# Attention step order rearranged, with the evacuation, inversion and stack-load schedule, the padding of the routing buffers and an early Exp table load

A Trainium2 kernel in raw Bass, reviewed for correctness before it was run.

## The reference

~~~python
import numpy as np
import jax
import jax.numpy as jnp
def _softmax(x, axis=-1):
    return jax.nn.softmax(x, axis=axis)
def _gelu(x):
    return jax.nn.gelu(x, approximate=True)
def _silu(x):
    return jax.nn.silu(x)
def _sigmoid(x):
    return jax.nn.sigmoid(x)
def _layernorm(x, axis=-1, eps=1e-05):
    m = jnp.mean(x, axis=axis, keepdims=True)
    v = jnp.var(x, axis=axis, keepdims=True)
    return (x - m) / jnp.sqrt(v + eps)
def _scatter_add(tgt, idx, src, axis=0):
    return tgt.at[idx].add(src)
def _segment_sum(src, seg, n):
    return jax.ops.segment_sum(src, seg, n)
kernel_name = 'mk_seq_postln_d1_jaxref_r4_94fb8f'
def setup_inputs(seed: int=0):
    np.random.seed(seed)
    _w = jnp.asarray
    def _L0_attn_setup():
        import math
        import jax, jax.numpy as jnp
        import numpy as np
        N_EMBD = 256
        N_HEAD = 16
        NUM_BUCKETS = 32
        MAX_DISTANCE = 128
        def _relative_position_bucket(relative_position, num_buckets=NUM_BUCKETS, max_distance=MAX_DISTANCE):
            rp = -jnp.minimum(relative_position, 0)
            max_exact = num_buckets // 2
            is_small = rp < max_exact
            rp_large = max_exact + (jnp.log(rp.astype(jnp.float32) / max_exact + 1e-10) / math.log(max_distance / max_exact) * (num_buckets - max_exact)).astype(jnp.int32)
            rp_large = jnp.minimum(rp_large, num_buckets - 1)
            return jnp.where(is_small, rp, rp_large)
        key = jax.random.key(seed)
        ks = jax.random.split(key, 6)
        B, T, C = (4, 512, N_EMBD)
        s_in = 1.0 / math.sqrt(C)
        x = jax.random.normal(ks[0], (B, T, C), dtype=jnp.float32)
        W_attn = jax.random.normal(ks[1], (3 * C, C), dtype=jnp.float32) * s_in
        b_attn = jnp.zeros((3 * C,), dtype=jnp.float32)
        W_proj = jax.random.normal(ks[2], (C, C), dtype=jnp.float32) * s_in
        b_proj = jnp.zeros((C,), dtype=jnp.float32)
        rel_emb = jax.random.normal(ks[3], (NUM_BUCKETS, N_HEAD), dtype=jnp.float32) * 0.02
        return {'x': x, 'W_attn': W_attn, 'b_attn': b_attn, 'W_proj': W_proj, 'b_proj': b_proj, 'rel_emb': rel_emb}
    _L0_attn_in = _L0_attn_setup()
    def _L0_ffn_setup():
        import jax, jax.numpy as jnp
        import numpy as np
        D_MODEL = 256
        HIDDEN = 1024
        N_ROUTING = 2
        key = jax.random.key(seed)
        ks = jax.random.split(key, 10)
        s = 0.02
        x = jax.random.normal(ks[0], (4, 1024, D_MODEL), dtype=jnp.float32)
        gate_w = jax.random.normal(ks[1], (N_ROUTING, D_MODEL), dtype=jnp.float32) * s
        w1 = jax.random.normal(ks[2], (N_ROUTING, D_MODEL, HIDDEN), dtype=jnp.float32) * s
        b1 = jax.random.normal(ks[3], (N_ROUTING, HIDDEN), dtype=jnp.float32) * s
        w2 = jax.random.normal(ks[4], (N_ROUTING, HIDDEN, D_MODEL), dtype=jnp.float32) * s
        b2 = jax.random.normal(ks[5], (N_ROUTING, D_MODEL), dtype=jnp.float32) * s
        sw1 = jax.random.normal(ks[6], (D_MODEL, HIDDEN), dtype=jnp.float32) * s
        sb1 = jax.random.normal(ks[7], (HIDDEN,), dtype=jnp.float32) * s
        sw2 = jax.random.normal(ks[8], (HIDDEN, D_MODEL), dtype=jnp.float32) * s
        sb2 = jax.random.normal(ks[9], (D_MODEL,), dtype=jnp.float32) * s
        return {'x': x, 'gate_w': gate_w, 'w1': w1, 'b1': b1, 'w2': w2, 'b2': b2, 'sw1': sw1, 'sb1': sb1, 'sw2': sw2, 'sb2': sb2}
    _L0_ffn_in = _L0_ffn_setup()
    _d = {'L0_attn_x': _L0_attn_in['x'], 'L0_attn_W_attn': _L0_attn_in['W_attn'], 'L0_attn_b_attn': _L0_attn_in['b_attn'], 'L0_attn_W_proj': _L0_attn_in['W_proj'], 'L0_attn_b_proj': _L0_attn_in['b_proj'], 'L0_attn_rel_emb': _L0_attn_in['rel_emb'], 'L0_ffn_gate_w': _L0_ffn_in['gate_w'], 'L0_ffn_w1': _L0_ffn_in['w1'], 'L0_ffn_b1': _L0_ffn_in['b1'], 'L0_ffn_w2': _L0_ffn_in['w2'], 'L0_ffn_b2': _L0_ffn_in['b2'], 'L0_ffn_sw1': _L0_ffn_in['sw1'], 'L0_ffn_sb1': _L0_ffn_in['sb1'], 'L0_ffn_sw2': _L0_ffn_in['sw2'], 'L0_ffn_sb2': _L0_ffn_in['sb2']}
    _x0 = _d['L0_attn_x']
    _d['L0_attn_x'] = jax.random.normal(jax.random.fold_in(jax.random.key(seed), 1), (4, 1024, 256), dtype=_x0.dtype)
    del _x0
    return _d
def reference(L0_attn_x, L0_attn_W_attn, L0_attn_b_attn, L0_attn_W_proj, L0_attn_b_proj, L0_attn_rel_emb, L0_ffn_gate_w, L0_ffn_w1, L0_ffn_b1, L0_ffn_w2, L0_ffn_b2, L0_ffn_sw1, L0_ffn_sb1, L0_ffn_sw2, L0_ffn_sb2):
    def _L0_attn_ref(x, W_attn, b_attn, W_proj, b_proj, rel_emb):
        import math
        import jax, jax.numpy as jnp
        import numpy as np
        N_EMBD = 256
        N_HEAD = 16
        NUM_BUCKETS = 32
        MAX_DISTANCE = 128
        def _relative_position_bucket(relative_position, num_buckets=NUM_BUCKETS, max_distance=MAX_DISTANCE):
            rp = -jnp.minimum(relative_position, 0)
            max_exact = num_buckets // 2
            is_small = rp < max_exact
            rp_large = max_exact + (jnp.log(rp.astype(jnp.float32) / max_exact + 1e-10) / math.log(max_distance / max_exact) * (num_buckets - max_exact)).astype(jnp.int32)
            rp_large = jnp.minimum(rp_large, num_buckets - 1)
            return jnp.where(is_small, rp, rp_large)
        B, T, C = x.shape
        H = N_HEAD
        D = C // H
        qkv = x @ W_attn.T + b_attn
        q, k, v = jnp.split(qkv, 3, axis=-1)
        q = q.reshape(B, T, H, D).transpose(0, 2, 1, 3)
        k = k.reshape(B, T, H, D).transpose(0, 2, 1, 3)
        v = v.reshape(B, T, H, D).transpose(0, 2, 1, 3)
        pos = jnp.arange(T)
        rel_pos = pos[None, :] - pos[:, None]
        buckets = _relative_position_bucket(rel_pos)
        rel_bias = rel_emb[buckets]
        rel_bias = rel_bias.transpose(2, 0, 1)[None]
        att = jnp.einsum('bhqd,bhkd->bhqk', q, k) * (1.0 / math.sqrt(D))
        att = att + rel_bias
        causal = jnp.tril(jnp.ones((T, T), dtype=bool))
        att = jnp.where(causal[None, None], att, -jnp.inf)
        att = jax.nn.softmax(att, axis=-1)
        y = jnp.einsum('bhqk,bhkd->bhqd', att, v)
        y = y.transpose(0, 2, 1, 3).reshape(B, T, C)
        y = y @ W_proj.T + b_proj
        return y
    def _L0_ffn_ref(x, gate_w, w1, b1, w2, b2, sw1, sb1, sw2, sb2):
        import jax, jax.numpy as jnp
        import numpy as np
        D_MODEL = 256
        HIDDEN = 1024
        N_ROUTING = 2
        B, S, D = x.shape
        xf = x.reshape(-1, D)
        gate_scores = xf @ gate_w.T
        gate_probs = jax.nn.softmax(gate_scores, axis=-1)
        top1 = jnp.argmax(gate_probs, axis=-1)
        one_hot = jax.nn.one_hot(top1, N_ROUTING, dtype=xf.dtype)
        masked = xf[None, :, :] * one_hot.T[:, :, None]
        h = jax.nn.relu(jnp.einsum('end,edh->enh', masked, w1) + b1[:, None, :])
        expert_out = jnp.einsum('enh,ehd->end', h, w2) + b2[:, None, :]
        routing_output = expert_out.sum(axis=0)
        shared = jax.nn.relu(xf @ sw1 + sb1) @ sw2 + sb2
        return (routing_output + shared).reshape(B, S, D)
    x = L0_attn_x
    x = _layernorm(x + _L0_attn_ref(x, L0_attn_W_attn, L0_attn_b_attn, L0_attn_W_proj, L0_attn_b_proj, L0_attn_rel_emb), axis=-1)
    x = _layernorm(x + _L0_ffn_ref(x, L0_ffn_gate_w, L0_ffn_w1, L0_ffn_b1, L0_ffn_w2, L0_ffn_b2, L0_ffn_sw1, L0_ffn_sb1, L0_ffn_sw2, L0_ffn_sb2), axis=-1)
    return x
_drawn_inputs = setup_inputs
def setup_inputs(seed=0):
    import zlib
    import numpy as np
    out = dict(_drawn_inputs(seed))
    spreads = {'L0_attn_b_attn': (0.0, 0.1), 'L0_attn_b_proj': (0.0, 0.1)}
    factors = {'L0_attn_rel_emb': 25.859, 'L0_ffn_b1': 5.17, 'L0_ffn_sb1': 6.774, 'L0_ffn_sb2': 2.81}
    for name, (base, spread) in spreads.items():
        noise = np.random.default_rng([zlib.crc32(name.encode()), seed]).standard_normal(out[name].shape)
        drawn = base * np.exp(spread * noise) if base else spread * noise
        out[name] = jnp.asarray(drawn.astype(out[name].dtype))
    for name, factor in factors.items():
        out[name] = (out[name] * factor).astype(out[name].dtype)
    return out
~~~

## The kernel before

This version passed the check below.

Parts that the change does not touch are left out, as marked.

~~~python
from contextlib import ExitStack
import numpy as np
import concourse.bass as bass
from concourse import mybir
F32 = mybir.dt.float32
F32R = mybir.dt.float32r
I32 = mybir.dt.int32
BF16 = mybir.dt.bfloat16
ALU = mybir.AluOpType
ACT = mybir.ActivationFunctionType
AX = mybir.AxisListType
P = 128
B, T, C = 4, 1024, 256
H, D = 16, 16
HID = 1024
E = 2
KC = C // P
TT = 512
NB = TT // P
TILES = B * T // TT
TPB = T // TT
HC = HID // P
UH = 4
UNITS = H // UH
KB = T // P
BUCKETS = 32
WIN = 2 * P
NPART = 2
STACK = 3 * D
GUARD = 2
KROWS = STACK + GUARD
ROWS_H = 64
EPS = 1e-5
ROW = C + 8
SLOTS_D = B * T + TT
EXP_TILES = TILES + 1
MASKED = -1.0e30
EXP_TOP = 72.0
EXP_BOTTOM = 65.0
NORM_SLACK = 1.015
SELF_SLACK = 0.01
WHOLE = [[(half, j, 0, TT, 0) for j in range(KB) if P * j <= TT * half] for half in range(TPB)]
WIDE, MIDDLE, NARROW = ([(half, NB * half + i, P * i, TT - P * i, col) for half in range(TPB)]
                        for i, col in ((1, 0), (2, 0), (3, TT - P)))
STEPS = [[x] for x in WHOLE[0]] + [[WIDE[0], NARROW[0]]]
STEPS += [[MIDDLE[0], MIDDLE[1][:4] + (TT // 2,)]]
STEPS += [[x] for x in WHOLE[1]] + [[WIDE[1], NARROW[1]]]
NSTEP = len(STEPS)
HALF_END = [max(s for s in range(NSTEP) if any(x[0] == half for x in STEPS[s])) + 1 for half in range(TPB)]
HALF_START = [min(s for s in range(NSTEP) if any(x[0] == half for x in STEPS[s])) for half in range(TPB)]
def output_pieces():
    summed, out = set(), []
    for s, blocks in enumerate(STEPS):
        pieces = []
        for half, j, q, w, col in blocks:
            at = q
            while at < q + w:
                end = at + P
                while end < q + w and ((half, end) in summed) == ((half, at) in summed):
                    end += P
                last = s + 1 == HALF_END[half] and (half, j) == [x[:2] for x in blocks if x[0] == half][-1] and end == q + w
                fresh = at == q and not any(x[0] == half for x in summed)
                pieces.append((half, j, at, end - at, col + at - q, fresh, last))
                at = end
            summed |= {(half, x) for x in range(q, q + w, P)}
        out.append(pieces)
    return out
PIECES = output_pieces()
PAIRS = UH // 2
SLOTS = 3
PBUFS = 6
ST_DMAS = 10
SKEW = 16
AP_UNITS = 2
# ... lines 75 to 81 left out
NEAR_STEPS = [s for s in range(NSTEP) if near(STEPS[s])]
def bucket_rows():
# ... lines 84 to 88 left out
    bucket = np.where(rp < exact, rp, np.minimum(large, BUCKETS - 1))
    rows = np.zeros((BUCKETS, 3 * P), np.float32)
    rows[bucket, np.arange(3 * P)] += 1
    rows[BUCKETS - 1] -= 1
    return rows
def build(nc, x, w_attn, b_attn, w_proj, b_proj, rel_emb, gate_w, w1, b1, w2, b2, sw1, sb1, sw2, sb2,
          buckets, out):
    with ExitStack() as ctx:
        def sb(name, shape, dt=F32):
            return ctx.enter_context(nc.sbuf_tensor(name, shape, dt))
        def dram(name, shape, dt):
            return nc.dram_tensor(name, shape, dt, kind="Internal").ap()
# ... lines 101 to 110 left out
        slots = ctx.enter_context(nc.psum_tensor("slots", [P, SLOTS, 2, TT], F32))
        o_ps = ctx.enter_context(nc.psum_tensor("o_ps", [P, 2, TT], F32))
        xs_d = dram("xs_d", [SLOTS_D, ROW], F32)
        base_d = dram("base_d", [SLOTS_D, C], F32)
        pad_row = sb("pad_row", [P, ROW])
        TILE_BYTES = NB * ROW * 4
        work_at = region(nc, ctx, "work", 8 * TILE_BYTES)
        shared_at = region(nc, ctx, "shared", 8 * NB * C * 4)
        v_all = overlay(nc, "v_all", [P, B * KB, C], F32, work_at)
        rs_row = ctx.enter_context(nc.sbuf_tensor("rs_row", [P, KC, T], F32, side="right"))
# ... lines 121 to 127 left out
        with ExitStack() as held:
            bias_t = held.enter_context(nc.sbuf_tensor("bias_t", [P, H, WIN], F32))
            wide = held.enter_context(nc.sbuf_tensor("wide", [1, 1], I32))
            neg_guard = held.enter_context(nc.sbuf_tensor("neg_guard", [P, 1], F32))
            guard_fill = held.enter_context(nc.sbuf_tensor("guard_fill", [P, GUARD, P], F32R))
            k_st = held.enter_context(nc.sbuf_tensor("k_st", [P, 2, UH // 2, T], F32R))
            q_first = held.enter_context(nc.sbuf_tensor("q_first", [P, UH // 2, T], F32R))
            q_second = held.enter_context(nc.sbuf_tensor("q_second", [P, UH // 2, T], F32R))
            v_st = held.enter_context(nc.sbuf_tensor("v_st", [P, UNITS, KB, UH, 2 * D], F32))
            st_ld = [ctx.enter_context(nc.semaphore(f"st_ld{i}")) for i in range(2)]
            ready = Ready(nc, ctx)
            first = project_in(nc, ctx, ready, slots, o_ps, ident, wp_hi, wp_lo, bp_row, v_all, shared_at, y_at, bias_t, wide, neg_guard, guard_fill, qk_d, guard_d, pad_row, rs_at,
                               k_st, v_st, q_first, st_ld, x_tiles, w_attn, b_attn, w_proj, b_proj, rel_emb, buckets)
            exact = exact_maxima(nc, ctx, ready, slots, o_ps, ident, bias_t, wide, qk_d, guard_d, q_first, st_ld, shared_at)
            heads = attend(nc, ctx, ready, slots, o_ps, v_all, bias_t, neg_guard, y_t, qk_d, guard_d, k_st, v_st,
                           [q_first, q_second], st_ld, shared_at, shared_w, shared_raw, sw1, sw2, tile, divide, rs_row,
                           xs_d, base_d, pad_row)
        ffn = feed_forward(nc, ctx, ready, slots, o_ps, ident, shared_w, shared_raw, shared_at, y_at, xs_d, base_d, pad_row,
                           out.rearrange("b t c -> (b t) c"), gate_w, w1, w2, (sb2, b2), tile, divide)
        with nc.Block() as block:
# ... lines 148 to 177 left out
class Ready:
    def __init__(self, nc, keep):
        def sem(name):
            return keep.enter_context(nc.semaphore(name))
# ... lines 182 to 206 left out
def load_guard(sp, guard_d, b, g, q_st, loaded):
    rows = guard_d[bass.ds(b, 1)].rearrange("o g h t -> (o g) h t")
    for side in range(2):
        at = ROWS_H * side + STACK
        heads = slice(UH * g + side, UH * g + side + UH - 1, 2)
        sp.dma_start(q_st[at:at + GUARD].bitcast(F32), rows[:, heads]).then_inc(loaded, 16)
def region(nc, ctx, name, size):
    at = -(-nc.sbuf_base // 32) * 32
    ctx.enter_context(nc.sbuf_tensor(name, [P, size // 4], F32))
# ... lines 216 to 218 left out
PRODUCTS = [(0, 0), (0, 1), (1, 0)]
# ... lines 220 to 228 left out
def project_in(nc, keep, ready, slots, o_ps, ident, wp_hi, wp_lo, bp_row, v_all, shared_at, y_at, bias_t, wide, neg_guard, guard_fill, qk_d, guard_d, pad_row, rs_at,
               k_st, v_st, q_first, st_ld, x_tiles, w_attn, b_attn, w_proj, b_proj, rel_emb, buckets):
    HG = H // KC
    with ExitStack() as ctx:
        def sb(name, shape, dt=F32):
            return ctx.enter_context(nc.sbuf_tensor(name, shape, dt))
        def sem(name):
            return keep.enter_context(nc.semaphore(name))
# ... lines 237 to 246 left out
        NC = 2 * KC
# ... lines 248 to 256 left out
        bias_rows = nc.dram_tensor("bias_rows", [SKEW, H, 3 * P], F32, kind="Internal").ap()
# ... lines 258 to 277 left out
        def scale_of(n):
            return float(D) ** -0.5 if n < KC else 1.0
        def w_place(n):
            return slots[:, 1 + n % 2, n // 2 % 2, 0:2 * P]
        def as_kept(n):
            src = w_place(n).rearrange("p (k o) -> p k o", k=KC)
            return src.rearrange("p k (h d) -> p k d h", h=HG) if n < 4 else src
        def sync(sp):
            w_rows = w_attn.rearrange("(n p) c -> p n c", p=P)
# ... lines 287 to 299 left out
            def spread_bias():
                sp.wait_ge(dist_sb, 1)
                sp.dma_start(bias_rows.rearrange("p h x -> h p x"),
                             by_dist[:, :].unsqueeze(1).to_broadcast([H, SKEW, 3 * P])).then_inc(dist_out, 16)
            def skew_bias(pieces):
                sp.wait_ge(dist_out, 16)
# ... lines 306 to 333 left out
            for part in range(GUARD):
# ... lines 335 to 337 left out
                sp.dma_start(guard_d[1:B, part].rearrange("b h t -> b (h t)").rearrange("b (p n) -> p b n", p=P),
                             src.unsqueeze(1).to_broadcast([P, B - 1, P])).then_inc(ready.guard_rows, 16)
        def gpsimd(pool):
            pool.memset(zeros[:, :], 0.0).then_inc(pool_set, 1)
# ... lines 342 to 349 left out
            pool.memset(v_st[:, :, :, :, :].rearrange("p g k h d -> p (g k h) d")[:, :, D:2 * D], 1.0).then_inc(ready.ones, 1)
            pool.memset(pad_row[:, 0:C], 0.0).then_inc(ready.ones, 1)
            pool.memset(pad_row[:, C:ROW], float(B * T)).then_inc(ready.ones, 1)
            def body(b, before, after):
                for t in range(TPB):
# ... lines 355 to 367 left out
        def scalar(act):
# ... lines 369 to 380 left out
                    n = TPB * b + t
                    for c in range(NC):
                        if c == NC - 1 and (t + 1 < TPB or after):
                            high_x(n + 1, (t + 1) % TPB, t or before)
                        m = NC * n + c
                        act.wait_ge(qk_ps, m + 1)
                        if c == 0 and before:
                            act.wait_ge(stored[t], 16 * NC * b)
                            act.wait_ge(self_ok, KC * (n - 1))
                        nc.scalar.activation(parts[:, t, c, 0], slots[:, 1 + c // 2, c % 2], ACT.Identity,
                                             bias=qk_bias[:, c:c + 1]).then_inc(high_ok, 1)
                        if c == 0 and n:
                            act.wait_ge(norm_ps, n)
                        act.wait_ge(high_ok, m + 1)
                        nc.scalar.activation(squares[:, c], parts[:, t, c, 0].bitcast(F32), ACT.Square).then_inc(sq_ok, 1)
            batches(act, B - 1, body)
            act.wait_ge(wide_ok, 5)
            nc.scalar.activation(tops[:, 5:6], tops[:, 4:5], ACT.Sqrt).then_inc(root_ok, 1)
        def vector(dve):
            dve.memset(member[:, :], 0.0).then_inc(member_ok, 1)
            dve.wait_ge(ident_ok, 1)
            dve.wait_ge(member_ok, 1)
            dve.tensor_reduce(member[:, 0:HG], ident[:, :].rearrange("p (d h) -> p h d", h=HG), AX.X, ALU.max
                              ).then_inc(member_ok, 1)
            def take_norms(n):
                dve.wait_ge(norm_ps, n + 1)
                dve.tensor_reduce(top_norm[:, bass.ds(n, 1)], norm_bank, AX.X, ALU.max).then_inc(normed, 1)
                dve.tensor_reduce(low_self[:, bass.ds(n, 1)], self_bank, AX.X, ALU.min).then_inc(normed, 1)
            def low_x(n, t):
                dve.wait_ge(xt_h, n + 1)
                dve.tensor_tensor(xt[1][:, t], slots[:, 0], xt[0][:, t].bitcast(F32), ALU.subtract).then_inc(xt_l, 1)
            def low_w(n):
                dve.wait_ge(wt_hi, n + 1)
                if n >= KC:
                    dve.tensor_tensor(order(low_of(n), n), as_kept(n), order(high_of(n), n).bitcast(F32), ALU.subtract
                                      ).then_inc(wt_lo, 1)
                    return
# ... lines 418 to 439 left out
            def keep_v(n, bank):
                dve.wait_ge(v_ps, n + 1)
                dve.tensor_tensor(v_all[:, bass.ds(NB * n, NB), :], bank.rearrange("p a (k c) -> p (a k) c", c=C),
                                  bv_row[:, :].unsqueeze(1).to_broadcast([P, NB, C]), ALU.add).then_inc(v_ev, 1)
            def body(b, before, after):
                for t in range(TPB):
# ... lines 446 to 462 left out
            def value(i):
                return tops[:, i:i + 1]
            def done(ins):
                steps[0] += 1
# ... lines 467 to 488 left out
            dve.wait_ge(filled, 1)
            everywhere = neg_guard[:, 0:1].to_broadcast([P, P])
            dve.tensor_copy(guard_fill[:, 0], everywhere).then_inc(ready.fill, 1)
            dve.wait_ge(ready.fill, 1)
# ... lines 493 to 495 left out
        def tensor(pe):
            def turn(n, t):
                pe.wait_ge(x_ld[t], 16 * (n // TPB + 1) if isinstance(n, int) else 16 * (turn.b + 1))
                if not (isinstance(n, int) and n == 0):
                    pe.wait_ge(xt_l, n)
# ... lines 501 to 578 left out
            pe.wait_ge(guard_set, 1)
            pe.matmul(slots[:, 0, 0, 0:1], one_row[:, :], tops[:, 12:13], start=True, stop=True).then_inc(guard_ps, 1)
        return Stage(sync, gpsimd, scalar, vector, tensor)
def exact_maxima(nc, keep, ready, slots, o_ps, ident, bias_t, wide, qk_d, guard_d, q_first, st_ld, shared_at):
    HG = H // KC
    STEPS_C = HG * KB
    PARTS_DMAS = 8
    with ExitStack() as ctx:
        def sb(name, shape, dt=F32):
            return ctx.enter_context(nc.sbuf_tensor(name, shape, dt))
        def sem(name):
            return keep.enter_context(nc.semaphore(name))
# ... lines 591 to 599 left out
        def sync(sp):
            rows = qk_d.rearrange("b c n (d h) t -> b c (n d) h t", h=HG)
            sp.wait_ge(ready.wide, 1)
            with sp.If(sp.value_load(wide[:, :], min_val=0, max_val=1) != 0):
# ... lines 604 to 606 left out
                with sp.Fori(0, B) as b:
                    with sp.Fori(0, KC) as c:
                        q_rows = rows[bass.ds(b, 1), bass.ds(c, 1)].rearrange("o e r h t -> (o e r) h t")
                        k_rows = rows[bass.ds(b, 1), bass.ds(KC + c, 1)].rearrange("o e r h t -> (o e r) h t")
                        for u in range(HG // UH):
                            sp.wait_ge(scored, STEPS_C * (KC * b + c) + STEPS_C // 2 * u + 1)
# ... lines 613 to 695 left out
def attend(nc, keep, ready, slots, o_ps, v_all, bias_t, neg_guard, y_t, qk_d, guard_d, k_st, v_st, q_st, st_ld, shared_at,
           shared_w, shared_raw, sw1, sw2, tile, divide, rs_row, xs_d, base_d, pad_row):
    with ExitStack() as ctx:
        def sb(name, shape, dt=F32):
            return ctx.enter_context(nc.sbuf_tensor(name, shape, dt))
        def sem(name):
            return keep.enter_context(nc.semaphore(name))
        probs = sb("probs", [P, PBUFS, 2, TT])
        o_sb = overlay(nc, "o_sb", [P, UNITS, T], F32, shared_at)
        sums, rsums = divide.sums, divide.rsums
        rsum_d = nc.dram_tensor("rsum_d", [UH, UNITS, T], F32, kind="Internal").ap()
        ones_ok = ready.ones; v_in = sem("v_in")
        s_ps = sem("s_ps"); biased = sem("biased"); exped = sem("exped"); pv_read = ready.outputs; o_ev = sem("o_ev")
        sum_in = sem("sum_in")
        rsum_ok = sem("rsum_ok"); rs_out = sem("rs_out")
        sw_ld = sem("sw_ld"); sw_high = sem("sw_high"); sw_low = ready.shared_low
        SU = NSTEP * PAIRS
        SB = SU * UNITS
        NEAR_U = len(NEAR_STEPS) * PAIRS
        HG = H // KC
        EVAC1, EVAC0, EVAC0_FIRST, REST, INVERT = (1, 1), (4, 0), (5, 1), (3, 1), (5, 0)
        y_out, rs_in, y_norm = divide.y_out, divide.rs_in, divide.y_norm
        def spread_sums(sp, b):
            sp.wait_ge(rsum_ok, b + 1)
            sp.dma_start(rsum_d.rearrange("j g (k q) -> (j g k) q", q=P), rsums[:, :]).then_inc(rs_out, 16)
            sp.wait_ge(rs_out, 16 * (b + 1))
            sp.wait_ge(y_norm, b + 1)
            for j in range(UH):
                for g2 in range(2):
                    base = D * (UH * g2 + j)
                    sp.dma_start(rs_row[base:base + D], rsum_d[j, g2::2, :].partition_broadcast(D)
                                 ).then_inc(rs_in, 16)
        def sync(sp):
            def load_stacks(b, g):
                buf = g % 2
                if g >= 2:
                    sp.wait_ge(s_ps, SB * b + SU * (g - 1))
                elif not (isinstance(b, int) and b == 0):
                    sp.wait_ge(s_ps, SB * b - SU * (1 - g))
# ... lines 735 to 738 left out
            def move_unit(b, g):
                dst = sp.snap(b * T) if not isinstance(b, int) else b * T
                sp.wait_ge(o_ev, 2 * (UNITS * b + g + 1))
                for j in range(UH):
                    base = D * (UH * (g % 2) + j)
                    sp.dma_start(y_t[base:base + D, g // 2, bass.ds(dst, T)], o_sb[32 * j:32 * j + D, g, :]
                                 ).then_inc(y_out[g], 16)
            def move_sums(b):
                sp.wait_ge(o_ev, 2 * UNITS * (b + 1))
                for j in range(UH):
                    sp.dma_start(sums[UNITS * KB * j:UNITS * KB * (j + 1), :],
                                 o_sb[32 * j + D:32 * j + D + 1].rearrange("o g (k q) -> o (g k) q", q=P)
                                 ).then_inc(sum_in, 16)
            for t in range(TPB):
                sp.wait_ge(ready.stored[t], 16 * 2 * KC * B)
            load_stacks(0, 1)
            sp.wait_ge(ready.norms, TILES)
            for i, src in enumerate((sw1, sw2)):
                sp.dma_start(shared_raw[:, i].rearrange("p (k c) -> p k c", c=src.shape[1]),
                             src.rearrange("(k p) c -> p k c", p=P)).then_inc(sw_ld, 16)
            def put_pads(n):
                rows = slice(TT * n, TT * n + TT)
                sp.dma_start(xs_d[rows].rearrange("(k p) c -> p k c", p=P),
                             pad_row[:, :].unsqueeze(1).to_broadcast([P, NB, ROW])).then_inc(ready.pads, 16)
                sp.dma_start(base_d[rows].rearrange("(k p) c -> p k c", p=P),
                             pad_row[:, 0:C].unsqueeze(1).to_broadcast([P, NB, C])).then_inc(ready.pads, 16)
            sp.wait_ge(ones_ok, 3)
            def body(b, before, after):
                if before:
                    move_sums(b - 1)
                    move_unit(b - 1, UNITS - 1)
                    spread_sums(sp, b - 1)
                load_stacks(b, 2)
                if after:
                    for n in range(EXP_TILES * b // (B - 1), EXP_TILES * (b + 1) // (B - 1)):
                        put_pads(n)
                move_unit(b, 0)
                load_stacks(b, 3)
                move_unit(b, 1)
                if after:
                    load_stacks(b + 1, 0)
                move_unit(b, 2)
                if after:
                    load_stacks(b + 1, 1)
                else:
                    sp.wait_ge(v_in, UNITS * B)
                    tile.load_x(sp, 0)
                    tile.load_x(sp, 1)
            batches(sp, B - 1, body)
            move_sums(B - 1)
            move_unit(B - 1, UNITS - 1)
# ... lines 790 to 804 left out
        def scalar(act):
            act.wait_ge(ready.guard, 1)
            def body(b, before, after):
                for g in range(UNITS):
                    for s in range(NSTEP):
                        w = sum(x_[3] for x_ in STEPS[s])
                        for pair in range(PAIRS):
                            k = SU * g + PAIRS * s + pair
                            if s in NEAR_STEPS:
                                act.wait_ge(biased, NEAR_U * (UNITS * b + g) + PAIRS * NEAR_STEPS.index(s) + pair + 1)
                            else:
                                act.wait_ge(s_ps, SB * b + k + 1)
                            if k >= PBUFS or before:
                                act.wait_ge(pv_read, SB * b + k - PBUFS + 1)
                            dst, src = probs[:, k % PBUFS, :, 0:w], slots[:, k % SLOTS, :, 0:w]
                            if before or g >= AP_UNITS:
                                nc.scalar.activation(dst, src, ACT.Exp).then_inc(exped, 1)
                            else:
                                nc.scalar.activation(dst, src, ACT.Exp, bias=neg_guard[:, 0:1]).then_inc(exped, 1)
            batches(act, B - 1, body)
            tile.root1(act, 0)
# ... lines 826 to 832 left out
        def vector(dve):
# ... lines 834 to 845 left out
                dve.reciprocal(rsums[:, :], sums[:, :]).then_inc(rsum_ok, 1)
            def shared_low(i):
                dve.wait_ge(sw_high, i + 1)
                dve.tensor_tensor(shared_w[1][:, i], shared_raw[:, i], shared_w[0][:, i].bitcast(F32), ALU.subtract
                                  ).then_inc(sw_low, 1)
            dve.wait_ge(ready.bias, 1)
            def between(b, g, s, pair, before, after):
                if (s, pair) == (0, 1) and not before and g == 0:
                    dve.wait_ge(ready.v, TPB)
                    load_v(0, 0)
                if (s, pair) == EVAC1:
                    if g >= 1:
                        evacuate(b, g - 1, 1)
                    elif before:
                        evacuate(b - 1, UNITS - 1, 1)
                    else:
                        for g_ in range(1, UNITS):
                            load_v(0, g_)
                if (s, pair) == (EVAC0 if g else EVAC0_FIRST):
                    evacuate(b, g, 0)
                if (s, pair) == REST:
                    if g >= 1 and after:
                        load_v(b + 1, g - 1)
                    if g == 0 and before:
                        load_v(b, UNITS - 1)
                if (s, pair) == INVERT and g == 0 and before:
                    invert(b - 1)
            def body(b, before, after):
                for g in range(UNITS):
                    for s in range(NSTEP):
                        if s in NEAR_STEPS:
                            for pair in range(PAIRS):
                                k = SU * g + PAIRS * s + pair
                                dve.wait_ge(s_ps, SB * b + k + 1)
                                h0 = UH * g + 2 * pair
                                for col, w, first in near(STEPS[s]):
                                    tile = slots[:, k % SLOTS, :, col:col + w]
                                    ins = dve.tensor_tensor(tile, tile, bias_t[:, h0:h0 + 2, first:first + w], ALU.add)
                                ins.then_inc(biased, 1)
                                between(b, g, s, pair, before, after)
                        else:
                            for pair in range(PAIRS):
                                between(b, g, s, pair, before, after)
            batches(dve, B - 1, body)
            evacuate(B - 1, UNITS - 1, 1)
# ... lines 891 to 896 left out
        def tensor(pe):
            def scores(b, i, pair, first):
                g, s = i // NSTEP, i % NSTEP
                buf = g % 2
                k = PAIRS * i + pair
                if s == 0 and pair == 0:
                    pe.wait_ge(st_ld[buf], 16 * ST_DMAS * (2 * b + g // 2 + 1))
                if k >= SLOTS:
                    pe.wait_ge(exped, SB * b + k - SLOTS + 1)
                elif not first:
                    last = max(x_ for x_ in range(SB) if x_ % SLOTS == k)
                    pe.wait_ge(exped, SB * b - SB + last + 1)
                for half, j, q, w, col in STEPS[s]:
                    q0 = TT * half + q
                    for h in range(2):
                        at = ROWS_H * h
                        ins = pe.matmul(slots[:, k % SLOTS, h, col:col + w],
                                        k_st[at:at + KROWS, buf, pair, P * j:P * j + P],
                                        q_st[buf][at:at + KROWS, pair, q0:q0 + w], start=True, stop=True)
                ins.then_inc(s_ps, 1)
            def outputs(b, i, before):
                g, s = i // NSTEP, i % NSTEP
                k = PAIRS * i
                pieces = PIECES[s]
# ... lines 921 to 935 left out
            for k in range(2 * PAIRS):
                if k == 1:
                    pe.wait_ge(ready.v, TILES)
                scores(0, k // PAIRS, k % PAIRS, True)
            def ahead(b, i, pair, before, after):
                n = UNITS * NSTEP
                if i < n:
                    scores(b, i, pair, not before)
                elif after:
                    scores(b + 1, i - n, pair, False)
            def body(b, before, after):
                for i in range(UNITS * NSTEP):
                    for pair in range(PAIRS):
                        ahead(b, i + 2, pair, before, after)
                    outputs(b, i, before)
            batches(pe, B - 1, body)
# ... lines 952 to 957 left out
M = 1 + E
NQ = M * HC
class Division:
    pass
def division(nc, ctx, y_t, rs_row):
    step = Division()
    step.y_out = [ctx.enter_context(nc.semaphore(f"y_out{g}")) for g in range(UNITS)]
    step.sums = ctx.enter_context(nc.sbuf_tensor("sums", [UH * UNITS * KB, P], F32))
    step.rsums = ctx.enter_context(nc.sbuf_tensor("rsums", [UH * UNITS * KB, P], F32))
    step.rs_in = ctx.enter_context(nc.semaphore("rs_in"))
    step.y_norm = ctx.enter_context(nc.semaphore("y_norm"))
    RS_DMAS = 2 * UH
# ... lines 970 to 979 left out
def tile_steps(nc, ctx, slots, ident, y_t, wp_hi, wp_lo, bp_row, work_at, TILE_BYTES, x_tiles, b1_d, divide):
    def sb(name, shape, dt=F32):
        return ctx.enter_context(nc.sbuf_tensor(name, shape, dt))
    def sem(name):
        return ctx.enter_context(nc.semaphore(name))
    def place(name, i, shape, dt):
        return overlay(nc, name, shape, dt, work_at + TILE_BYTES * i)
    x_sb = [place("x_sb0", 0, [P, NB, C], F32)[:, :, :], sb("x_sb1", [P, NB, C])[:, :, :]]
    x1 = [place(f"x1_{i}", 1 + i, [P, NB, ROW], F32) for i in range(2)]
    base = place("base", 3, [P, NB, C], F32)[:, :, :]
    yh, yl, xt_hi, xt_lo = (place(name, 4 + i, [P, KC, TT], F32R)[:, :, :]
# ... lines 991 to 1014 left out
    def residual(pool, t):
        pool.wait_ge(x_ld2[t % 2], 16 * (t // 2 + 1))
        pool.tensor_tensor(x_sb[t % 2], x_sb[t % 2], bp_row[:, :].unsqueeze(1).to_broadcast([P, NB, C]), ALU.add).then_inc(xb_ok, 1)
    def first_high_y(pool):
        pool.tensor_copy(yh, y_t[:, :, 0:TT]).then_inc(yh_ok, 1)
# ... lines 1020 to 1118 left out
def feed_forward(nc, ctx, ready, slots, o_ps, ident, shared_w, shared_raw, shared_at, y_at, xs_d, base_d, pad_row, out_rows, gate_w,
                 w1, w2, b2s, tile, divide):
    def sb(name, shape, dt=F32):
        return ctx.enter_context(nc.sbuf_tensor(name, shape, dt))
    def sem(name):
        return ctx.enter_context(nc.semaphore(name))
# ... lines 1125 to 1177 left out
    FIRST = TILES
    LAST_T = TILES - 1
    LAST_U = TILES + EXP_TILES - 1
    def w1_of(u, part):
        w = shared_w[part][:, 0] if u < FIRST else cur_w[(u - FIRST) % 2][part][:, :]
        return w.rearrange("p (k h) -> p k h", h=HID)
    def w2_chunk(u, part, q, e):
# ... lines 1185 to 1193 left out
    GATE_AT = (4, 5)
    SPLIT_U, CONST_U, CONST_AT = 1, 5, 4
    LN2_AT = 2
    def turn_at(u):
        return 5 if u < LAST_T else 6
    def pieces_after(u):
        return [n for n in range(E * 4) if SPLIT_U + n // 2 == u]
    def blocks(u):
        return NB if u < LAST_U else NB // 2
    def cols(t):
        return slice(NB * t, NB * t + NB)
    def sync_start(sp):
        sp.wait_ge(ready.outputs, NSTEP * PAIRS * UNITS * B)
        for e in range(E):
            sp.dma_start(gate_r[:, e, :], gate_w[e].partition_broadcast(P)).then_inc(ld_gate, 16)
# ... lines 1209 to 1211 left out
    def sync(sp):
        for n in range(E * 4):
            e, k = n // 4, n % 4
            if k < 2:
                src = w1[e][P * k:P * k + P, :]
                sp.dma_start(piece(n, experts_raw), src).then_inc(w_ld[n], 16)
            else:
                src = w2[e][TT * (k - 2):TT * (k - 2) + TT, :].rearrange("(k p) c -> p k c", p=P)
                sp.dma_start(piece(n, experts_raw).rearrange("p (k c) -> p k c", c=C), src).then_inc(w_ld[n], 16)
# ... lines 1221 to 1230 left out
        def load_rows(j):
            nk = blocks(FIRST + j)
            src = xs_d[bass.ds(rows_of(j), P * nk)].rearrange("(k p) c -> p k c", p=P)
            sp.dma_start(xs_sb[j % 2][:, 0:nk, :], src).then_inc(xs_ld[j % 2], 16)
        def load_base(j):
            nk = blocks(FIRST + j)
            src = base_d[bass.ds(rows_of(j), P * nk)].rearrange("(k p) c -> p k c", p=P)
            sp.dma_start(bs_sb[j % 2][:, 0:nk, :], src).then_inc(bs_ld[j % 2], 16)
        sp.wait_ge(route_ok, 2)
# ... lines 1240 to 1251 left out
        load_base(1)
        for j in range(EXP_TILES - 2):
            sp.wait_ge(xt_ps2, FIRST + j + 1)
            sp.wait_ge(id_ok, j + 1)
# ... lines 1256 to 1261 left out
    def gpsimd(pool):
        tile.low_y(pool, 1)
        pool.wait_ge(ready.outputs, NSTEP * PAIRS * UNITS * B)
        pool.memset(every_m[:, :], 1.0).then_inc(made, 1)
        pool.wait_ge(made, 1)
        pool.affine_select(out=before_m[:, :], in_=every_m[:, :], compare_op=ALU.is_gt, fill=0.0, base=0,
                           pattern=[[1, P]], channel_multiplier=-1).then_inc(made, 1)
        pool.iota(token_id[:, :], pattern=[[P, TILES * NB]], base=0, channel_multiplier=1,
                  allow_small_or_imprecise_dtypes=True).then_inc(made, 1)
        pool.iota(tile_start[:, :], pattern=[[TT, TILES]], base=TT // 2, channel_multiplier=0,
                  allow_small_or_imprecise_dtypes=True).then_inc(made, 1)
        for i in range(2):
            pool.memset(x1[i][:, :, C + 1:ROW], 0.0).then_inc(made, 1)
        def scatter(rows, src, t, done):
            for k in range(NB):
                pool.indirect_dma_start(rows[:, :], bass.IndirectOffsetOnAxis(slot_i[:, t % 2, k:k + 1], 0),
                                        src[:, k, :], None).then_inc(done, 16)
        def put_base(t):
            pool.wait_ge(acc_ok, NB * (t + 1))
            scatter(base_d, base, t, bs_done)
        def put_rows(t):
            pool.wait_ge(slot_ok, t + 1)
            pool.wait_ge(id_col, t + 1)
            if t == 0:
                pool.wait_ge(made, 6)
                pool.wait_ge(ready.pads, 32 * EXP_TILES)
            scatter(xs_d, x1[t % 2], t, xs_done[t % 2])
        def own_b1(j, e):
            pool.tensor_copy(b1_cur[:, j % 2, :], b1_c[:, bass.ds(1 + e, 1), :].rearrange("p o k -> p (o k)")
                             ).then_inc(b1_ok, 1)
        divide.batch(pool, B - 1)
        for t in range(LAST_T):
            if t:
                put_base(t - 1)
            if t + 2 < TILES:
                tile.residual(pool, t + 2)
            put_rows(t)
        put_rows(LAST_T)
        put_base(LAST_T - 1)
        pool.wait_ge(route_ok, 2)
        pool.wait_ge(tile.ld_b1, 16 * M)
        expert = [pool.value_load(expert_i[0:1, j:j + 1], min_val=0, max_val=1) for j in range(2)]
        for j in range(2):
            own_b1(j, expert[j])
        put_base(LAST_T)
        def put_out(j):
            for k in range(blocks(FIRST + j)):
                if j == EXP_TILES - 1 or k == 0:
                    pool.wait_ge(o_ok, NB * j + (k + 1 if j == EXP_TILES - 1 else NB))
                pool.indirect_dma_start(out_rows[:, :], bass.IndirectOffsetOnAxis(id_i[:, j % 2, k:k + 1], 0),
                                        o_out[:, k, :], None, bounds_check=B * T - 1, oob_is_err=False
                                        ).then_inc(out_done, 16)
        pool.wait_ge(const_ok, 1)
        for j in range(EXP_TILES):
            if j < 2:
                e = expert[j]
            else:
                e = pool.value_load(expert_i[0:1, j:j + 1], min_val=0, max_val=1)
                pool.wait_ge(hf_ok, HC * (FIRST + j - 1))
# ... lines 1321 to 1327 left out
            pool.tensor_tensor(bs_sb[j % 2][:, 0:nk, :], bs_sb[j % 2][:, 0:nk, :],
                               other_row[:, bass.ds(e, 1), :].to_broadcast([P, nk, C]), ALU.add).then_inc(bs_ok, 1)
            if j:
                put_out(j - 1)
        put_out(EXP_TILES - 1)
    def scalar(act):
        act.wait_ge(tile.ld_b1, 16 * M)
# ... lines 1335 to 1337 left out
        def root2_last(k):
            act.wait_ge(mv2_ok, NB * (EXP_TILES - 1) + k + 1)
            nc.scalar.activation(sd2[:, k:k + 1], mv2[:, k, 1:2], ACT.Sqrt, bias=eps_c[:, 0:1]).then_inc(sd2_ok, 1)
        tile.high_y(act, 1)
        for u in range(LAST_U + 1):
            if u >= FIRST:
                act.wait_ge(b1_ok, u - FIRST + 1)
            for q in range(HC):
                n = HC * u + q
                bias = b1_c[:, 0, q:q + 1] if u < FIRST else b1_cur[:, (u - FIRST) % 2, q:q + 1]
                act.wait_ge(l1_ps, n + 1)
                if n >= 2:
# ... lines 1350 to 1642 left out
_INS = ['L0_attn_x', 'L0_attn_W_attn', 'L0_attn_b_attn', 'L0_attn_W_proj', 'L0_attn_b_proj', 'L0_attn_rel_emb',
        'L0_ffn_gate_w', 'L0_ffn_w1', 'L0_ffn_b1', 'L0_ffn_w2', 'L0_ffn_b2', 'L0_ffn_sw1', 'L0_ffn_sb1',
        'L0_ffn_sw2', 'L0_ffn_sb2']
def kernel(**inputs):
# ... lines 1647 to 1650 left out
    for name in _INS:
        arrays[name] = np.ascontiguousarray(inputs[name])
        args.append(nc.dram_tensor(name, arrays[name].shape, F32, kind="ExternalInput").ap())
    arrays["buckets"] = bucket_rows()
    args.append(nc.dram_tensor("buckets", arrays["buckets"].shape, F32, kind="ExternalInput").ap())
    args.append(nc.dram_tensor("out", (B, T, C), F32, kind="ExternalOutput").ap())
# ... lines 1657 to 1659 left out
~~~

## The change

The step list of each attention unit now opens with the three far blocks of the second half, which need no bias add, and ends with that half's near blocks. The vector engine can then evacuate the previous unit while scores and exponentials keep flowing. The row-sum inversion moves into the next unit, the stack load for unit 2 is issued ahead of the sum spreading, and an extra `ACT.Exp` brings in the table before attention starts. Padding traffic shrinks: one tile of `xs_d` is written from `pad_row` and copied to the other eight in large DRAM-to-DRAM transfers, and `base_d` is no longer padded.

~~~diff
--- before.py
+++ after.py
@@ -41,11 +41,11 @@
 SELF_SLACK = 0.01
 WHOLE = [[(half, j, 0, TT, 0) for j in range(KB) if P * j <= TT * half] for half in range(TPB)]
 WIDE, MIDDLE, NARROW = ([(half, NB * half + i, P * i, TT - P * i, col) for half in range(TPB)]
                         for i, col in ((1, 0), (2, 0), (3, TT - P)))
-STEPS = [[x] for x in WHOLE[0]] + [[WIDE[0], NARROW[0]]]
+STEPS = [[x] for x in WHOLE[1][0:3]] + [[x] for x in WHOLE[0]] + [[WIDE[0], NARROW[0]]]
 STEPS += [[MIDDLE[0], MIDDLE[1][:4] + (TT // 2,)]]
-STEPS += [[x] for x in WHOLE[1]] + [[WIDE[1], NARROW[1]]]
+STEPS += [[WIDE[1], NARROW[1]]] + [[x] for x in WHOLE[1][:2:-1]]
 NSTEP = len(STEPS)
 HALF_END = [max(s for s in range(NSTEP) if any(x[0] == half for x in STEPS[s])) + 1 for half in range(TPB)]
 HALF_START = [min(s for s in range(NSTEP) if any(x[0] == half for x in STEPS[s])) for half in range(TPB)]
 def output_pieces():
@@ -395,8 +395,9 @@
                         nc.scalar.activation(squares[:, c], parts[:, t, c, 0].bitcast(F32), ACT.Square).then_inc(sq_ok, 1)
             batches(act, B - 1, body)
             act.wait_ge(wide_ok, 5)
             nc.scalar.activation(tops[:, 5:6], tops[:, 4:5], ACT.Sqrt).then_inc(root_ok, 1)
+            nc.scalar.activation(tops[:, 14:15], tops[:, 4:5], ACT.Exp, scale=-1.0)
         def vector(dve):
             dve.memset(member[:, :], 0.0).then_inc(member_ok, 1)
             dve.wait_ge(ident_ok, 1)
             dve.wait_ge(member_ok, 1)
@@ -712,9 +713,9 @@
         SU = NSTEP * PAIRS
         SB = SU * UNITS
         NEAR_U = len(NEAR_STEPS) * PAIRS
         HG = H // KC
-        EVAC1, EVAC0, EVAC0_FIRST, REST, INVERT = (1, 1), (4, 0), (5, 1), (3, 1), (5, 0)
+        EVAC1, EVAC0, REST, INVERT = (1, 1), (NSTEP - 1, 1), (3, 1), (0, 1)
         y_out, rs_in, y_norm = divide.y_out, divide.rs_in, divide.y_norm
         def spread_sums(sp, b):
             sp.wait_ge(rsum_ok, b + 1)
             sp.dma_start(rsum_d.rearrange("j g (k q) -> (j g k) q", q=P), rsums[:, :]).then_inc(rs_out, 16)
@@ -756,20 +757,24 @@
             for i, src in enumerate((sw1, sw2)):
                 sp.dma_start(shared_raw[:, i].rearrange("p (k c) -> p k c", c=src.shape[1]),
                              src.rearrange("(k p) c -> p k c", p=P)).then_inc(sw_ld, 16)
             def put_pads(n):
-                rows = slice(TT * n, TT * n + TT)
-                sp.dma_start(xs_d[rows].rearrange("(k p) c -> p k c", p=P),
-                             pad_row[:, :].unsqueeze(1).to_broadcast([P, NB, ROW])).then_inc(ready.pads, 16)
-                sp.dma_start(base_d[rows].rearrange("(k p) c -> p k c", p=P),
-                             pad_row[:, 0:C].unsqueeze(1).to_broadcast([P, NB, C])).then_inc(ready.pads, 16)
+                if n == 0:
+                    sp.dma_start(xs_d[0:TT].rearrange("(k p) c -> p k c", p=P),
+                                 pad_row[:, :].unsqueeze(1).to_broadcast([P, NB, ROW])).then_inc(ready.pads, 16)
+                else:
+                    sp.wait_ge(ready.pads, 16)
+                    lines = xs_d.rearrange("(n r) c -> n (r c)", n=EXP_TILES)
+                    sp.dma_start(lines[n].rearrange("(a x) -> a x", a=16),
+                                 lines[0].rearrange("(a x) -> a x", a=16)).then_inc(ready.pads, 16)
             sp.wait_ge(ones_ok, 3)
             def body(b, before, after):
                 if before:
                     move_sums(b - 1)
                     move_unit(b - 1, UNITS - 1)
+                load_stacks(b, 2)
+                if before:
                     spread_sums(sp, b - 1)
-                load_stacks(b, 2)
                 if after:
                     for n in range(EXP_TILES * b // (B - 1), EXP_TILES * (b + 1) // (B - 1)):
                         put_pads(n)
                 move_unit(b, 0)
@@ -860,16 +865,16 @@
                         evacuate(b - 1, UNITS - 1, 1)
                     else:
                         for g_ in range(1, UNITS):
                             load_v(0, g_)
-                if (s, pair) == (EVAC0 if g else EVAC0_FIRST):
+                if (s, pair) == EVAC0:
                     evacuate(b, g, 0)
                 if (s, pair) == REST:
                     if g >= 1 and after:
                         load_v(b + 1, g - 1)
                     if g == 0 and before:
                         load_v(b, UNITS - 1)
-                if (s, pair) == INVERT and g == 0 and before:
+                if (s, pair) == INVERT and g == 1 and before:
                     invert(b - 1)
             def body(b, before, after):
                 for g in range(UNITS):
                     for s in range(NSTEP):
@@ -1283,9 +1288,9 @@
             pool.wait_ge(slot_ok, t + 1)
             pool.wait_ge(id_col, t + 1)
             if t == 0:
                 pool.wait_ge(made, 6)
-                pool.wait_ge(ready.pads, 32 * EXP_TILES)
+                pool.wait_ge(ready.pads, 16 * EXP_TILES)
             scatter(xs_d, x1[t % 2], t, xs_done[t % 2])
         def own_b1(j, e):
             pool.tensor_copy(b1_cur[:, j % 2, :], b1_c[:, bass.ds(1 + e, 1), :].rearrange("p o k -> p (o k)")
                              ).then_inc(b1_ok, 1)
~~~

## The check

The check is the build for the chip, then a run in the instruction-level simulator with its race detector on. The run must end, and the outputs must be finite and agree with the reference within bounds. The ways it can end:

A. it passes
B. a data race: two accesses to the same memory (SBUF, PSUM or DRAM) that nothing orders, a PSUM bank conflict among them
C. a semaphore race: a wait that different increments can meet, or an increment or clear that is not ordered with a wait and can change what the wait sees
D. deadlock or hang: instructions wait on each other for ever, whether the build finds the cycle, the simulator stops, or the run times out
E. NaN or inf turns up in an output or on the way
F. wrong values: finite, but they differ from the reference by more than the check allows
G. a read of memory that was never written or still holds another tile's data, or an access out of bounds
H. the build refuses the kernel: no space, an operand or instruction that the hardware rules do not allow, or a check of the builder such as low-precision accumulation
I. the chip stops the program with an error

## The review, before the run

**Step order.** `NSTEP` stays 9. The new order is half 1 j=0,1,2; half 0 j=0; wide0 with narrow0; the two middles; wide1 with narrow1; half 1 j=4, then j=3. The set of blocks is unchanged. `HALF_START` becomes [3, 0] and `HALF_END` becomes [6, 9]. Each half's first step covers all 512 columns, so `fresh` lands on one full-width piece and no accumulation piece is split. `NEAR_STEPS` should become 3..8, still six entries, so `NEAR_U` and the `biased` counts agree on both engines.

**Evacuation.** Half 0 is evacuated at (8, 1) and half 1 at the next unit's (1, 1), so `o_ev` still alternates 0, 1.
- At (8, 1) the vector engine needs outputs through step 5. PE issues these before the step 8 scores, because scores run two steps ahead.
- At (1, 1) it needs outputs of step 8, whose `biased` increments precede it in program order.
- Steps 0 to 2 have no bias add, so ACT does not wait on the vector engine there.
- PE's first output matmul of the next unit waits on that evacuation, and nothing closes a cycle.
- The exact PE waits are in omitted lines.

**Inversion and SP order.** `invert(b - 1)` at unit 1 (0, 1) follows `move_sums(b - 1)`, which SP issues once `o_ev` reaches 8b. `load_stacks(b, 2)` needs only `SB * b + SU` scores, that is, unit 0. `spread_sums` then waits for `rsum_ok`, which the vector engine reaches without unit 2 or 3 stacks. `sums` is overwritten only after SP has passed `rsum_ok`. No deadlock found.

**v_st.** `REST` at (3, 1) still follows `EVAC1` at (1, 1).

**Extra Exp.** It reads `tops[:, 4:5]` after `wide_ok` 5, as the Sqrt does. With `scale=-1.0` and a value the Sqrt already takes, the result lies in [0, 1]. It has no increment, but later ACT increments follow it in order. Column 14 must exist and be free; the shape of `tops` is not shown.

**Pads of xs_d.** Batches 0 to 2 cover n = 0..2, 3..5 and 6..8. Only the n=0 transfer is outstanding at the first `sp.wait_ge(ready.pads, 16)`, so that wait is exact. Nine transfers of 16 make 144, which matches `16 * EXP_TILES`. The scatter waits for all of them, so line 0 is not overwritten while it is being copied. Each line is 512 × 264 elements, and 135168 / 16 = 8448, so the shapes agree.

**Pads of base_d, the least trusted place.** The old code zeroed all of `base_d`; the new code writes none of it in `put_pads`. The only remaining writer in the visible code is `scatter(base_d, base, t, bs_done)`, which writes exactly 4096 token rows.

The reader is `load_base(j)`, which loads `P * nk` consecutive rows. Eight tiles of 512 rows plus a last tile of 256 make 4352 rows. At least 256 of the loaded rows were therefore never written, for any routing. The simulator holds NaN there.

The next visible consumer is `pool.tensor_tensor(bs_sb[...], bs_sb[...], other_row...)`, which computes on those rows. The second layernorm presumably follows.

The pad ids are `float(B * T)` = 4096, and `put_out` uses `bounds_check=B * T - 1` with `oob_is_err=False`. The NaN rows are dropped before `out`, and the arithmetic appears to be row-wise, so the output itself could be clean. That holds only if the simulator tolerates non-finite intermediates. A simulator that stops on a non-finite operand or result would fail at this load or at the Pool add.

Chances: A 31%, B 6%, C 2%, D 5%, E 38%, F 2%, G 13%, H 3%, I 0%.

Forecast: E

## The result

The version produced NaN or inf.

~~~text
NonfiniteError: base_d has 15104 nan elements, 11.5234375%
~~~

## The repair

A later version passed the same check. Against the failing version:

~~~diff
--- before.py
+++ after.py
@@ -752,42 +752,46 @@
                                  ).then_inc(sum_in, 16)
             for t in range(TPB):
                 sp.wait_ge(ready.stored[t], 16 * 2 * KC * B)
             load_stacks(0, 1)
             sp.wait_ge(ready.norms, TILES)
             for i, src in enumerate((sw1, sw2)):
                 sp.dma_start(shared_raw[:, i].rearrange("p (k c) -> p k c", c=src.shape[1]),
                              src.rearrange("(k p) c -> p k c", p=P)).then_inc(sw_ld, 16)
             def put_pads(n):
-                if n == 0:
-                    sp.dma_start(xs_d[0:TT].rearrange("(k p) c -> p k c", p=P),
-                                 pad_row[:, :].unsqueeze(1).to_broadcast([P, NB, ROW])).then_inc(ready.pads, 16)
-                else:
-                    sp.wait_ge(ready.pads, 16)
-                    lines = xs_d.rearrange("(n r) c -> n (r c)", n=EXP_TILES)
-                    sp.dma_start(lines[n].rearrange("(a x) -> a x", a=16),
-                                 lines[0].rearrange("(a x) -> a x", a=16)).then_inc(ready.pads, 16)
+                for dst, width in ((xs_d, ROW), (base_d, C)):
+                    if n:
+                        sp.wait_ge(ready.pads, 32)
+                        lines = dst.rearrange("(n a r) c -> n a (r c)", n=EXP_TILES, a=16)
+                        sp.dma_start(lines[n], lines[0]).then_inc(ready.pads, 16)
+                    else:
+                        sp.dma_start(dst[0:TT].rearrange("(k p) c -> p k c", p=P),
+                                     pad_row[:, 0:width].unsqueeze(1).to_broadcast([P, NB, width])).then_inc(ready.pads, 16)
             sp.wait_ge(ones_ok, 3)
             def body(b, before, after):
                 if before:
                     move_sums(b - 1)
                     move_unit(b - 1, UNITS - 1)
                 load_stacks(b, 2)
                 if before:
                     spread_sums(sp, b - 1)
-                if after:
-                    for n in range(EXP_TILES * b // (B - 1), EXP_TILES * (b + 1) // (B - 1)):
-                        put_pads(n)
+                pads = range(EXP_TILES * b // (B - 1), EXP_TILES * (b + 1) // (B - 1)) if after else ()
+                for n in pads[0:1]:
+                    put_pads(n)
                 move_unit(b, 0)
                 load_stacks(b, 3)
+                for n in pads[1:2]:
+                    put_pads(n)
                 move_unit(b, 1)
                 if after:
                     load_stacks(b + 1, 0)
+                for n in pads[2:]:
+                    put_pads(n)
                 move_unit(b, 2)
                 if after:
                     load_stacks(b + 1, 1)
                 else:
                     sp.wait_ge(v_in, UNITS * B)
                     tile.load_x(sp, 0)
                     tile.load_x(sp, 1)
             batches(sp, B - 1, body)
             move_sums(B - 1)
@@ -1283,19 +1287,19 @@
                                         src[:, k, :], None).then_inc(done, 16)
         def put_base(t):
             pool.wait_ge(acc_ok, NB * (t + 1))
             scatter(base_d, base, t, bs_done)
         def put_rows(t):
             pool.wait_ge(slot_ok, t + 1)
             pool.wait_ge(id_col, t + 1)
             if t == 0:
                 pool.wait_ge(made, 6)
-                pool.wait_ge(ready.pads, 16 * EXP_TILES)
+                pool.wait_ge(ready.pads, 32 * EXP_TILES)
             scatter(xs_d, x1[t % 2], t, xs_done[t % 2])
         def own_b1(j, e):
             pool.tensor_copy(b1_cur[:, j % 2, :], b1_c[:, bass.ds(1 + e, 1), :].rearrange("p o k -> p (o k)")
                              ).then_inc(b1_ok, 1)
         divide.batch(pool, B - 1)
         for t in range(LAST_T):
             if t:
                 put_base(t - 1)
             if t + 2 < TILES:
~~~

## Which parts matter

Each of these was run through the same check:

- only the part of the repair at lines 761 to 768 (from `if n == 0:`) of the failing version: passed the check
- only the part of the repair at lines 777 to 782 (from `if after:`) of the failing version: deadlocked ("DeadlockException: Deadlock detected! / simulate(): machine quiescent with 41 timeline(s) still parked — deadlock: /   core 0 I-10232: parked on DeviceAcquire { device: Engine { engine: PE, component: WAIT_STAGE }, role: OTHER, parts: DeviceParts { mask: 65535, mode: 0 } }")
- only the part of the repair at lines 1292 to 1292 (from `pool.wait_ge(ready.pads, 16 * EXP_TILES)`) of the failing version: deadlocked ("DeadlockException: Deadlock detected! / simulate(): machine quiescent with 41 timeline(s) still parked — deadlock: /   core 0 I-10238: parked on DeviceAcquire { device: Engine { engine: PE, component: WAIT_STAGE }, role: OTHER, parts: DeviceParts { mask: 65535, mode: 0 } }")

## Why

The fault is in `put_pads`. The passing version filled both buffers for every `n`, including `base_d` from `pad_row[:, 0:C]`, which Pool sets to 0.0. The failing version writes `xs_d` only. The one visible writer left for `base_d` is `scatter(base_d, base, t, bs_done)`.

That scatter covers 8 tiles of 512 tokens, so 4096 rows of the 4608 in `SLOTS_D`. The reader, `load_base(j)`, takes consecutive rows. Eight loads of `P * NB` = 512 rows and one of 256 make 4352. If the loads do not overlap, at least 256 loaded rows have no writer, whatever the routing.

The message fits one such load. 15104 is 59 × 256, and 11.5234375% is 59/512, so the examined region is 131072 elements, which is 512 rows of `C` = 256. That is the size of one full `load_base` transfer, and 59 of its rows were never written. It cannot be the last load, which has 256 rows. The tool names `base_d`, so the check stopped on the DRAM source and not on the later Pool add into `bs_sb`. Which `j` it was is not shown. Why the gap is 59 rows depends on the routing and on `rows_of`, whose lines are left out.

The cure is the new `put_pads`. Its loop `for dst, width in ((xs_d, ROW), (base_d, C))` pads both buffers. For `n` = 0 it writes two first tiles from `pad_row`. For each other `n` it copies them, after `sp.wait_ge(ready.pads, 32)`. Only those two transfers are outstanding at the first such wait, so 32 means that both have landed. This part alone passed. It gives the rows a defined value again and does not merely silence the check. The rewritten `rearrange` names the same bytes and is not the cure.

The wait `32 * EXP_TILES` belongs to the new count: 18 transfers of 16 make 288. Alone it deadlocks. SP issues nine transfers in `attend`, 144 in all, and the later Pool wait in `put_rows(0)` asks for 288, so Pool stays there. The scatters behind that wait never run, and the engines that need the scattered rows stop too. The message shows PE parked; the PE wait in question is not printed.

With `put_pads` fixed alone, the old wait of 144 is met by half of the 288. It passed, but that wait no longer proves that every pad has landed. The Trainium skill's page "DMA: Bandwidth & Descriptors" says only the full increment means the data is there. What else orders the pads before the scatter in that run is not shown, so the new wait is the sound companion though the check did not demand it.

Spreading the pads between the unit moves has nothing to do with the NaN. The run limited to lines 777 to 782 deadlocked. By line numbers it takes in `pads[0:1]` and `pads[1:2]`, while `pads[2:]` goes in after line 784. So at most six of nine transfers are issued, 96 against a wait of 144, and Pool again never passes `put_rows(0)`. That deadlock comes from taking part of a move, not from the original fault.

The evidence does not settle whether `out` would have been right had the check let the NaN through.

## On a chip

Probably no visible harm: a chip would load whatever bytes lay in those DRAM rows, and the pad ids of `float(B * T)` are past `bounds_check=B * T - 1`, so `put_out` drops those rows. This rests on the visible code and on the arithmetic between load and store being row by row, parts of which are left out; nothing was run on a chip.

## The review in hindsight

The review named the cause and the letter. The deciding step was to count the writers of `base_d` against its readers: "Eight tiles of 512 rows plus a last tile of 256 make 4352 rows", against 4096 scattered rows. That shows unwritten rows in the loads without knowing the routing, provided the loads do not overlap; the review took this for granted, though `rows_of` is left out.

It also separated two questions: whether the NaN reaches `out`, which the pad ids appear to prevent, and whether a non-finite value on the way already stops the run. It left the stopping point open as "at this load or at the Pool add"; the message naming `base_d` settles it as the load. No other flaw is visible. Its count of nine pad transfers against `16 * EXP_TILES` fits the two deadlocked part runs, which both break that balance.

## What to carry to other kernels

When a change removes an initialising write to save traffic, count the rows that readers load against the rows that the remaining writers cover; here 4352 loaded against 4096 scattered was enough, if the loads do not overlap. Dropping pad rows at the final store does not help if the check stops on a non-finite source in the middle. When the number of DMAs on a semaphore changes, change the final wait with it: a wait above the total deadlocks, and one below it can pass while no longer proving that the data has landed.
